# A change to a kernel

A Trainium2 kernel in Tile. Each change is traced through the code before it is run; then its result is given, and at the end why.

## The reference

~~~python
import numpy as np
import jax
import jax.numpy as jnp
def _softmax(x, axis=-1):
    return jax.nn.softmax(x, axis=axis)
def _gelu(x):
    return jax.nn.gelu(x, approximate=True)
def _silu(x):
    return jax.nn.silu(x)
def _sigmoid(x):
    return jax.nn.sigmoid(x)
def _layernorm(x, axis=-1, eps=1e-5):
    m = jnp.mean(x, axis=axis, keepdims=True)
    v = jnp.var(x, axis=axis, keepdims=True)
    return (x - m) / jnp.sqrt(v + eps)
def _scatter_add(tgt, idx, src, axis=0):
    return tgt.at[idx].add(src)
def _segment_sum(src, seg, n):
    return jax.ops.segment_sum(src, seg, n)
kernel_name = 'mk_adj_resnorm_d2_adj_512_ea45e1'
def setup_inputs(seed: int = 0):
    np.random.seed(seed)
    _w = jnp.asarray
    def _rec_inputs():
        import jax
        import jax.numpy as jnp
        _gk = jax.random.key(seed)
        x = -0.0005207 + 1.001 * jax.random.normal(jax.random.fold_in(_gk, 1), (3327, 512), jnp.float32)
        _a = jax.random.bernoulli(jax.random.fold_in(_gk, 2), 0.00120228, (3327, 3327))
        _a = jnp.logical_or(_a, jnp.swapaxes(_a, -1, -2))
        _a = jnp.logical_or(_a, jnp.eye(3327, dtype=bool))
        _af = _a.astype(jnp.float32)
        adj = _af
        return x, adj
    x, adj = _rec_inputs()
    def _L0_gnn_setup():
        import jax, jax.numpy as jnp
        import numpy as np
        N, F, H, FO = (4096, 512, 4, 128)
        NEG_INF = -10000000000.0
        LRELU_ALPHA = 0.2
        key = jax.random.key(seed)
        k_x, k_a, k_w, k_as, k_an = jax.random.split(key, 5)
        X = jax.random.normal(k_x, (N, F), dtype=jnp.float32)
        A = (jax.random.uniform(k_a, (N, N)) < 0.01).astype(jnp.float32)
        A = jnp.minimum(A + jnp.eye(N, dtype=jnp.float32), 1.0)
        W = jax.random.normal(k_w, (H, F, FO), dtype=jnp.float32) * 0.05
        b = jnp.zeros((H, FO), dtype=jnp.float32)
        a_self = jax.random.normal(k_as, (H, FO), dtype=jnp.float32) * 0.05
        a_neigh = jax.random.normal(k_an, (H, FO), dtype=jnp.float32) * 0.05
        return {'X': X, 'A': A, 'W': W, 'b': b, 'a_self': a_self, 'a_neigh': a_neigh}
    _L0_gnn_all = _L0_gnn_setup()
    _L0_gnn_in = {k: v for k, v in _L0_gnn_all.items() if k in ('W', 'b', 'a_self', 'a_neigh', )}
    del _L0_gnn_all
    def _L1_gnn_setup():
        import jax, jax.numpy as jnp
        import numpy as np
        N = 6144
        D_IN = 512
        D_OUT = 512
        DENSITY = 0.005
        key = jax.random.key(seed)
        ks = jax.random.split(key, 12)
        x = jax.random.normal(ks[0], (N, D_IN), dtype=jnp.float32)
        adj_a = (jax.random.uniform(ks[1], (N, N)) < DENSITY).astype(jnp.float32)
        adj_b = (jax.random.uniform(ks[2], (N, N)) < DENSITY).astype(jnp.float32)
        W_sa = jax.random.normal(ks[3], (D_IN, D_OUT), dtype=jnp.float32) * (1.414 / np.sqrt(D_IN + D_OUT))
        a_sa = jax.random.normal(ks[4], (1, 2 * D_OUT), dtype=jnp.float32) * (1.414 / np.sqrt(1 + 2 * D_OUT))
        stdv = 1.0 / np.sqrt(D_OUT)
        W_gcnb = jax.random.uniform(ks[5], (D_IN, D_OUT), minval=-stdv, maxval=stdv, dtype=jnp.float32)
        b_gcnb = jax.random.uniform(ks[6], (D_OUT,), minval=-stdv, maxval=stdv, dtype=jnp.float32)
        s = 1.0 / np.sqrt(2 * D_IN)
        Wa = jax.random.uniform(ks[7], (1, 2 * D_IN), minval=-s, maxval=s, dtype=jnp.float32)
        ba = jax.random.uniform(ks[8], (1,), minval=-s, maxval=s, dtype=jnp.float32)
        Wb = jax.random.uniform(ks[9], (1, 2 * D_IN), minval=-s, maxval=s, dtype=jnp.float32)
        bb = jax.random.uniform(ks[10], (1,), minval=-s, maxval=s, dtype=jnp.float32)
        return {'x': x, 'adj_a': adj_a, 'adj_b': adj_b, 'W_sa': W_sa, 'a_sa': a_sa, 'W_gcnb': W_gcnb, 'b_gcnb': b_gcnb, 'Wa': Wa, 'ba': ba, 'Wb': Wb, 'bb': bb}
    _L1_gnn_all = _L1_gnn_setup()
    _L1_gnn_in = {k: v for k, v in _L1_gnn_all.items() if k in ('W_sa', 'a_sa', 'W_gcnb', 'b_gcnb', 'Wa', 'ba', 'Wb', 'bb', )}
    del _L1_gnn_all
    return {
        "x": x,
        "adj": adj,
        "L0_gnn_W": _L0_gnn_in["W"],
        "L0_gnn_b": _L0_gnn_in["b"],
        "L0_gnn_a_self": _L0_gnn_in["a_self"],
        "L0_gnn_a_neigh": _L0_gnn_in["a_neigh"],
        "L1_gnn_W_sa": _L1_gnn_in["W_sa"],
        "L1_gnn_a_sa": _L1_gnn_in["a_sa"],
        "L1_gnn_W_gcnb": _L1_gnn_in["W_gcnb"],
        "L1_gnn_b_gcnb": _L1_gnn_in["b_gcnb"],
        "L1_gnn_Wa": _L1_gnn_in["Wa"],
        "L1_gnn_ba": _L1_gnn_in["ba"],
        "L1_gnn_Wb": _L1_gnn_in["Wb"],
        "L1_gnn_bb": _L1_gnn_in["bb"],
    }
def reference(x, adj, L0_gnn_W, L0_gnn_b, L0_gnn_a_self, L0_gnn_a_neigh, L1_gnn_W_sa, L1_gnn_a_sa, L1_gnn_W_gcnb, L1_gnn_b_gcnb, L1_gnn_Wa, L1_gnn_ba, L1_gnn_Wb, L1_gnn_bb):
    import jax
    import jax.numpy as jnp
    def _L0_gnn_ref(X, A, W, b, a_self, a_neigh):
        import jax, jax.numpy as jnp
        import numpy as np
        N, F, H, FO = (4096, 512, 4, 128)
        NEG_INF = -10000000000.0
        LRELU_ALPHA = 0.2
        feats = jnp.einsum('nf,hfo->hno', X, W)
        e_s = jnp.einsum('hno,ho->hn', feats, a_self)
        e_n = jnp.einsum('hno,ho->hn', feats, a_neigh)
        logits = e_s[:, :, None] + e_n[:, None, :]
        logits = jnp.where(logits > 0, logits, LRELU_ALPHA * logits)
        logits = logits + NEG_INF * (1.0 - A)[None, :, :]
        attn = jax.nn.softmax(logits, axis=-1)
        out = jnp.einsum('hnm,hmo->hno', attn, feats)
        out = out + b[:, None, :]
        out = jnp.transpose(out, (1, 0, 2)).reshape(X.shape[0], -1)
        return jax.nn.relu(out)
    def _L1_gnn_ref(x, adj_a, adj_b, W_sa, a_sa, W_gcnb, b_gcnb, Wa, ba, Wb, bb):
        import jax, jax.numpy as jnp
        import numpy as np
        N = 6144
        D_IN = 512
        D_OUT = 512
        DENSITY = 0.005
        type_sum_a = adj_a @ x
        type_sum_b = adj_b @ x
        attn_a = jax.nn.sigmoid(jnp.concatenate([type_sum_a, x], axis=1) @ Wa.T + ba)
        attn_b = jax.nn.sigmoid(jnp.concatenate([type_sum_b, x], axis=1) @ Wb.T + bb)
        h = x @ W_sa
        Hd = h.shape[1]
        s_left = h @ a_sa[0, :Hd]
        s_right = h @ a_sa[0, Hd:]
        scores = s_left[:, None] + s_right[None, :]
        e = jnp.where(adj_a != 0, jnp.exp(-jax.nn.leaky_relu(scores, 0.01)), 0.0)
        attn = e / (jnp.sum(e, axis=1, keepdims=True) + 1e-05)
        x_a = attn @ h
        x_b = adj_b @ (x @ W_gcnb) + b_gcnb
        return jax.nn.sigmoid(attn_a * x_a + attn_b * x_b)
    x = _layernorm(x + _L0_gnn_ref(x, adj, L0_gnn_W, L0_gnn_b, L0_gnn_a_self, L0_gnn_a_neigh), axis=-1)
    x = _layernorm(x + _L1_gnn_ref(x, adj, adj, L1_gnn_W_sa, L1_gnn_a_sa, L1_gnn_W_gcnb, L1_gnn_b_gcnb, L1_gnn_Wa, L1_gnn_ba, L1_gnn_Wb, L1_gnn_bb), axis=-1)
    return x
~~~

## The kernel

This version passes the check below. Parts that the changes do not touch are left out, as marked.

~~~python
from contextlib import ExitStack
import concourse.bass as bass
import concourse.tile as tile
from concourse import mybir
from concourse.masks import make_identity
from concourse._compat import with_exitstack
F32 = mybir.dt.float32
AF = mybir.ActivationFunctionType
ALU = mybir.AluOpType
AX = mybir.AxisListType
# ... lines 11 to 18 stand in the diff
    cut = rows - rows % 16
    if cut:
# ... lines 21 to 28 stand in the diff
    xT: bass.AP,
    adj: bass.AP,
    adjT: bass.AP,
    W0: bass.AP,
    b0: bass.AP,
    a_self: bass.AP,
    a_neigh: bass.AP,
    W_sa: bass.AP,
    a_sa: bass.AP,
    W_g: bass.AP,
    b_g: bass.AP,
    Wa: bass.AP,
    ba: bass.AP,
    Wb: bass.AP,
    bb: bass.AP,
    out: bass.AP,
):
    nc = tc.nc
    N, F = x.shape
    H, _, FO = W0.shape
    KT = F // P
    NT = (N + P - 1) // P
    NFULL = N // P
    def rows(t):
        return min(P, N - t * P)
    def load_adjT(dst, t0, g, n0, nw):
        if rows(t0 + g - 1) == P:
            nc.sync.dma_start(
                dst[:, :g, :nw],
                adjT[t0 * P : (t0 + g) * P, n0 : n0 + nw].rearrange("(t p) n -> p t n", p=P),
            )
        else:
            assert g == 1
            load_rows(nc, dst[:, 0, :nw], adjT[t0 * P : N, n0 : n0 + nw], N - t0 * P)
    def groups(g):
        full = [(t, min(g, NFULL - t)) for t in range(0, NFULL, g)]
        return full + ([(NFULL, 1)] if NFULL < NT else [])
    const = ctx.enter_context(tc.tile_pool(name="const", bufs=1))
    ident = const.tile([P, P], F32, name="ident")
    make_identity(nc, ident)
    ones = const.tile([P, 32], F32, name="ones")
# ... lines 70 to 74 left out
    bias0 = const.tile([P, F], F32, name="bias0")
    nc.sync.dma_start(bias0, row_bcast(b0, F))
    bias_g = const.tile([P, F], F32, name="bias_g")
# ... lines 78 to 85 left out
    x1_pool = ctx.enter_context(tc.tile_pool(name="x1", bufs=1))
    x1 = x1_pool.tile([P, NT, F], F32, name="x1")
    def transpose_bcast(dst, col, nr):
        nc.tensor.transpose(dst, col.to_broadcast([nr, P]), ident[:nr, :nr])
    def normalise(pool, t0, tiles, stats):
        nt = len(tiles)
# ... lines 92 to 106 left out
    with tc.tile_pool(name="feats", bufs=1) as feats_pool:
        feats = feats_pool.tile([P, NT, F], F32, name="feats")
        with tc.tile_pool(name="p0", bufs=1) as p0, tc.tile_pool(name="p0s", bufs=2) as p0s, tc.tile_pool(
            name="p0ps", bufs=2, space=PSUM
        ) as ps0:
            w0 = p0.tile([P, KT, H, FO], F32, name="w0")
# ... lines 113 to 115 left out
            for s, a in enumerate((a_self, a_neigh)):
                a_row = p0s.tile([P, F], F32, tag="a_row", name=f"a_row{s}")
                nc.sync.dma_start(a_row, row_bcast(a, F))
                for k in range(KT):
                    prod = p0s.tile([P, H, FO], F32, tag="prod", name=f"prod{s}_{k}")
# ... lines 121 to 123 left out
            CH = 2 * P
            for c0 in range(0, N, CH):
                cw = min(CH, N - c0)
                xc = p0s.tile([P, KT, CH], F32, tag="xc", name=f"xc{c0}")
# ... lines 128 to 131 left out
                    pf = ps0.tile([P, F], F32, tag="pf", name=f"pf{t}")
# ... lines 133 to 140 left out
                    pr = ps0.tile([P, H, P], F32, tag="pr", name=f"pr{t}")
# ... lines 142 to 145 left out
            mx = p0.tile([P, NT, H, NC3], F32, name="mx")
            nc.vector.memset(mx, 0.0)
            MC = (N + NC3 - 1) // NC3
# ... lines 149 to 170 left out
        NB, G = 512, 4
        with tc.tile_pool(name="m0", bufs=2) as m0p, tc.tile_pool(name="m0o", bufs=1, space=PSUM) as pso, tc.tile_pool(
# ... lines 173 to 177 left out
                rr = m0p.tile([P, 2, H, NB], F32, tag="rr", name=f"rr{n0}")
# ... lines 179 to 181 left out
                        pt = pst.tile([P, H, P], F32, tag="pt", name=f"prr{t}_{s}")
# ... lines 183 to 219 left out
                sT = m0p.tile([P, NB], F32, tag="sT", name=f"sT{n0}", bufs=1)
# ... lines 221 to 223 left out
                stats = m0p.tile([P, 4, 2], F32, tag="stats", name=f"stats{n0}")
# ... lines 225 to 228 left out
                    pt = pst.tile([P, H, P], F32, tag="pt", name=f"po_t{t}")
# ... lines 230 to 241 left out
                    st6 = m0p.tile([P, 6], F32, tag="st6", name=f"st6_{t}")
# ... lines 243 to 245 left out
    hg = ctx.enter_context(tc.tile_pool(name="hg", bufs=1))
    hf = hg.tile([P, NT, F], F32, name="hf")
    gf = hg.tile([P, NT, F], F32, name="gf")
    NCOL = 6
    pc = hg.tile([P, NT, NCOL], F32, name="pc")
# ... lines 251 to 253 left out
    with tc.tile_pool(name="p1", bufs=1) as p1, tc.tile_pool(name="p1s", bufs=2) as p1s, tc.tile_pool(
        name="p1ps", bufs=2, space=PSUM
    ) as ps1:
        wsa = p1.tile([P, KT, F], F32, name="wsa")
        nc.sync.dma_start(wsa, W_sa.rearrange("(k p) o -> p k o", p=P))
        wg = p1.tile([P, KT, F], F32, name="wg")
        nc.sync.dma_start(wg, W_g.rearrange("(k p) o -> p k o", p=P))
        v1 = p1.tile([P, KT, NCOL], F32, name="v1")
        for s in range(2):
            a_row = p1s.tile([P, F], F32, tag="a_row", name=f"asa_row{s}")
            nc.sync.dma_start(a_row, row_bcast(a_sa, F, s * F))
            for k in range(KT):
                prod = p1s.tile([P, F], F32, tag="prod", name=f"sprod{s}_{k}")
                nc.vector.tensor_mul(prod, wsa[:, k], a_row)
                nc.vector.tensor_reduce(v1[:, k, s : s + 1], prod, AX.X, ALU.add)
        with nc.allow_non_contiguous_dma(reason="four vectors of 512, onto partitions"):
            for i, w in enumerate((Wa, Wb)):
                for s in range(2):
                    src = w[0:1, s * F : (s + 1) * F].rearrange("o (k p) -> p (o k)", p=P)
                    nc.sync.dma_start(v1[:, :, 2 + 2 * s + i], src)
        for t in range(NT):
            r = rows(t)
            pt = ps1.tile([P, KT, P], F32, tag="pt", name=f"x1t{t}")
            for k in range(KT):
                nc.tensor.transpose(pt[:, k, :r], x1[:r, t, k * P : (k + 1) * P], ident[:r, :r])
            xt1 = p1s.tile([P, KT, P], F32, tag="xt1", name=f"xt1_{t}")
            nc.scalar.copy(xt1[:, :, :r], pt[:, :, :r])
            pcol = ps1.tile([P, NCOL], F32, tag="pcol", name=f"pcol{t}")
            ph = ps1.tile([P, F], F32, tag="ph", name=f"ph{t}")
            pg = ps1.tile([P, F], F32, tag="pg", name=f"pg{t}")
            for k in range(KT):
                first, last = k == 0, k == KT - 1
# ... lines 286 to 295 left out
    NJ, G = 3, 4
    NB = NJ * P
    with tc.tile_pool(name="m1", bufs=2) as m1p, tc.tile_pool(name="m1o", bufs=1, space=PSUM) as pso, tc.tile_pool(
        name="m1t", bufs=2, space=PSUM
    ) as pst:
        for n0 in range(0, N, NB):
# ... lines 302 to 304 left out
            for j, t in enumerate(tiles):
                r = rows(t)
                pt = pst.tile([P, 2, P], F32, tag="pt", name=f"psr{t}")
# ... lines 308 to 310 left out
            acc = m1p.tile([P, 3, NB], F32, tag="acc", name=f"acc{n0}", bufs=1)
            nc.gpsimd.memset(acc, 0.0)
            pa = [pso.tile([P, F], F32, tag=f"pa{j}", name=f"pa{j}_{n0}") for j in range(len(tiles))]
            pb = [pso.tile([P, F], F32, tag=f"pb{j}", name=f"pb{j}_{n0}") for j in range(len(tiles))]
            for t0, g in groups(G):
                at = m1p.tile([P, G, NB], F32, tag="at", name=f"at{n0}_{t0}")
                load_adjT(at, t0, g, n0, nw)
                for t in range(t0, t0 + g):
# ... lines 319 to 327 left out
                    nc.scalar.activation(ev, ev, AF.Exp)
                    first, last = t == 0, t == NT - 1
                    for j, tn in enumerate(tiles):
                        c = slice(j * P, j * P + rows(tn))
                        nc.tensor.matmul(pa[j][: rows(tn)], e[:r, c], hf[:r, t, :], start=first, stop=last)
                        nc.tensor.matmul(
                            pb[j][: rows(tn)], at[:r, t - t0, c], gf[:r, t, :], start=first, stop=last
                        )
                    nc.vector.tensor_add(acc[:r, 0, :nw], acc[:r, 0, :nw], ev)
                    for i in range(2):
                        nc.vector.scalar_tensor_tensor(
                            acc[:r, 1 + i, :nw], a, pc[:r, t, 2 + i : 3 + i], acc[:r, 1 + i, :nw], ALU.mult, ALU.add
                        )
            stats = m1p.tile([P, 4, 2], F32, tag="stats", name=f"stats1_{n0}")
            for j, t in enumerate(tiles):
                r = rows(t)
                pd = pst.tile([P, 3], F32, tag="pt", name=f"pd1_{t}")
                for i in range(3):
                    nc.tensor.matmul(
                        pd[:r, i : i + 1], acc[:, i, j * P : j * P + r], ones[:, 0:1], start=True, stop=True
                    )
                gate = m1p.tile([P, 4], F32, tag="gate", name=f"gate{t}")
                for i in range(2):
                    nc.scalar.activation(
                        gate[:r, i : i + 1], pd[:r, 1 + i : 2 + i], AF.Sigmoid, bias=gbias[:r, t, i : i + 1]
                    )
                nc.vector.tensor_scalar_add(gate[:r, 2:3], pd[:r, 0:1], 1e-5)
                nc.vector.reciprocal(gate[:r, 2:3], gate[:r, 2:3])
                nc.vector.tensor_mul(gate[:r, 3:4], gate[:r, 0:1], gate[:r, 2:3])
                za = m1p.tile([P, F], F32, tag="za", name=f"za{t}")
                zb = m1p.tile([P, F], F32, tag="zb", name=f"zb{t}")
                nc.scalar.activation(za[:r], pa[j][:r], AF.Copy, scale=gate[:r, 3:4])
                nc.vector.tensor_add(zb[:r], pb[j][:r], bias_g[:r])
                nc.vector.scalar_tensor_tensor(za[:r], zb[:r], gate[:r, 1:2], za[:r], ALU.mult, ALU.add)
                nc.scalar.activation(za[:r], za[:r], AF.Sigmoid)
                y = x1[:r, t, :]
                nc.vector.tensor_add(y, y, za[:r])
                st6 = m1p.tile([P, 6], F32, tag="st6", name=f"st6b_{t}")
                nc.vector.bn_stats(st6[:r], y)
                nc.vector.bn_aggr(stats[:r, j, :], st6[:r])
            normalise(m1p, f"b{n0}", tiles, stats)
# ... lines 369 to 374 stand in the diff
    "adj": "adj",
    "adjT": "adj",
    "W0": "L0_gnn_W",
    "b0": "L0_gnn_b",
    "a_self": "L0_gnn_a_self",
    "a_neigh": "L0_gnn_a_neigh",
    "W_sa": "L1_gnn_W_sa",
    "a_sa": "L1_gnn_a_sa",
    "W_g": "L1_gnn_W_gcnb",
    "b_g": "L1_gnn_b_gcnb",
    "Wa": "L1_gnn_Wa",
    "ba": "L1_gnn_ba",
# ... lines 387 to 392 stand in the diff
    from concourse.bass_utils import run_bass_kernel_spmd
    nc = bacc.Bacc("TRN2", target_bir_lowering=False, num_devices=1)
# ... lines 395 to 401 stand in the diff
    out = nc.dram_tensor("out_0", shape, F32, kind="ExternalOutput").ap()
    with tile.TileContext(nc) as tc:
        gat_then_gated_gnn(tc, *args.values(), out)
    return run_bass_kernel_spmd(nc, [arrays], core_ids=[0]).results[0]["out_0"]
~~~

## The check

Each version is built for the chip and then run in the instruction-level simulator with its race detector on. The run must end, and the outputs must be finite and agree with the reference within bounds. A version can fail by a data race, a semaphore race, a deadlock, NaN or inf, wrong values, a read of memory that it has not written, or a refusal by the build. The simulator fills memory that was never written with NaN and refuses most reads of bytes that still belong to an earlier tile. Tile gives a tile its slot at its first write; tiles of one tag take their slots in the order in which the code first writes them, while other ready work may be reordered; a deadlock over slots is found when the kernel is built.

## Change 1, to the kernel above

~~~diff
--- before.py
+++ after.py
@@ -11,8 +11,21 @@
 PSUM = bass.MemoryType.PSUM
 P = 128
 LN_EPS = 1e-5
+I32 = mybir.dt.int32
 BIG = 1e30
 NEG = 1e10
+NG = (12, 14)
+S = 24
+CAPS = (23, 14, 12, 11, 10, 10, 9, 9, 8, 7, 7, 6) + (23, 14, 12, 12, 11, 10, 10, 9, 9, 8, 8, 7, 6, 5)
+LW = 32
+ND = 25
+LEVELS = 4
+U = 6
+GB = 7
+AT = 10
+PIECES = 3
+NCOL = 6
+GRP = 4
 def row_bcast(src, n, offset=0):
     return bass.AP(tensor=src.tensor, offset=src.offset + offset, ap=[[0, P], [1, n]])
 def load_rows(nc, dst, src, rows):
@@ -21,8 +34,655 @@
         nc.sync.dma_start(dst[:cut], src[:cut])
     if cut < rows:
         nc.sync.dma_start(dst[cut:rows], src[cut:rows])
+def top8(nc, pool, dst, src, width, tag, i):
+    for r in range(S // 8):
+        nc.vector.max(dst[:, 8 * r : 8 * r + 8], src)
+        if 8 * (r + 1) < S:
+            rest = pool.tile([P, width], F32, tag=f"top{tag}", name=f"top{tag}{i}_{r}", bufs=2)
+            nc.vector.match_replace(rest, dst[:, 8 * r : 8 * r + 8], src, 0.0)
+            src = rest
 @with_exitstack
-def gat_then_gated_gnn(
+def sparse_pass(
+    ctx: ExitStack,
+    tc: tile.TileContext,
+    flag: bass.AP,
+    x: bass.AP,
+    xT: bass.AP,
+    adjT: bass.AP,
+    W0: bass.AP,
+    b0: bass.AP,
+    a_self: bass.AP,
+    a_neigh: bass.AP,
+    W_sa: bass.AP,
+    a_sa: bass.AP,
+    W_g: bass.AP,
+    b_g: bass.AP,
+    Wa: bass.AP,
+    ba: bass.AP,
+    Wb: bass.AP,
+    bb: bass.AP,
+    out: bass.AP,
+):
+    nc = tc.nc
+    N, F = out.shape
+    NP = x.shape[0]
+    H, _, FO = W0.shape
+    KT = F // P
+    NT = NP // P
+    assert len(CAPS) == NT == sum(NG) and NP == N + 1
+    HC = F // 2 + H
+    ROW = F + 2 * H
+    CH = 512
+    chunks = list(range(0, NP, CH))
+    T0 = (0, NG[0])
+    ctx.enter_context(tc.manual_schedule())
+    const = ctx.enter_context(tc.tile_pool(name="const", bufs=1))
+    dram = ctx.enter_context(tc.tile_pool(name="dram", bufs=1, space=bass.MemoryType.DRAM))
+    table0 = dram.tile([NP, ROW], F32, name="table0")
+    table1 = dram.tile([NP, ROW], F32, name="table1")
+    lists = [dram.tile([n * P, LW], I32, name=f"lists{i}") for i, n in enumerate(NG)]
+    def scatter(group, dst, rows, src, last=None):
+        put = nc.gpsimd.indirect_dma_start(
+            out=dst, out_offset=bass.IndirectOffsetOnAxis(ap=rows, axis=0), in_=src, in_offset=None,
+            bounds_check=last, oob_is_err=last is None,
+        ).ins
+        tc.declare_no_dep(put, group=group, reason="their rows are disjoint")
+        tc.add_to_no_dep_group(group, put)
+        nc.gpsimd.nop(nofuse=True)
+    x1a = ctx.enter_context(tc.tile_pool(name="x1a", bufs=1))
+    x1 = [x1a.tile([P, NG[0], ROW], F32, name="x1a"), None]
+    srt = [const.tile([P, n, LW], I32, name=f"srt{i}") for i, n in enumerate(NG)]
+    ident = const.tile([P, P], F32, name="ident")
+    ones = const.tile([P, P], F32, name="ones")
+    bias0 = const.tile([P, F], F32, name="bias0")
+    bias_g = const.tile([P, F], F32, name="bias_g")
+    bias6 = const.tile([P, NCOL], F32, name="bias6")
+    v1 = const.tile([P, KT, NCOL], F32, name="v1")
+    def place(j):
+        return (0, j) if j < NG[0] else (1, j - NG[0])
+    def own(j):
+        g, i = place(j)
+        return srt[g][:, i, S : S + 1]
+    def row1(j):
+        g, i = place(j)
+        return x1[g][:, i, :]
+    p0 = tc.alloc_tile_pool(name="p0", bufs=1, side="right")
+    psl = tc.alloc_tile_pool(name="psl", bufs=1, space=PSUM, side="right")
+    pj = tc.alloc_tile_pool(name="pj", bufs=1, side="left")
+    psf = tc.alloc_tile_pool(name="psf", bufs=2, space=PSUM, side="left")
+    w0 = pj.tile([P, KT, 2, HC], F32, name="w0")
+    for h in range(H):
+        nc.sync.dma_start(
+            w0[:, :, h // 2, (h % 2) * FO : (h % 2 + 1) * FO], W0[h].rearrange("(k p) o -> p k o", p=P)
+        )
+    a_rows = []
+    for s, a in enumerate((a_neigh, a_self)):
+        a_row = pj.tile([P, F], F32, name=f"a_row{s}")
+        nc.scalar.dma_start(a_row, row_bcast(a, F))
+        a_rows.append(a_row)
+    xcs = {}
+    def load_x(i):
+        if i < len(chunks):
+            c0 = chunks[i]
+            cw = min(CH, NP - c0)
+            xc = xcs[i] = pj.tile([P, KT, CH], F32, tag="xc", name=f"xc{c0}", bufs=3)
+            nc.scalar.dma_start(xc[:, :, :cw], xT[:, c0 : c0 + cw].rearrange("(k p) n -> p k n", p=P))
+    load_x(0)
+    load_x(1)
+    wsa0 = pj.tile([P, KT, F], F32, name="wsa0")
+    nc.scalar.dma_start(wsa0, W_sa.rearrange("(k p) o -> p k o", p=P))
+    asa_rows = []
+    for s in range(2):
+        a_row = pj.tile([P, F], F32, name=f"asa_row{s}")
+        nc.scalar.dma_start(a_row, row_bcast(a_sa, F, s * F))
+        asa_rows.append(a_row)
+    load_x(2)
+    with nc.allow_non_contiguous_dma(reason="four vectors of 512, onto partitions"):
+        for i, w in enumerate((Wa, Wb)):
+            for s in range(2):
+                src = w[0:1, s * F : (s + 1) * F].rearrange("o (k p) -> p (o k)", p=P)
+                nc.scalar.dma_start(v1[:, :, 3 * s + 1 + i], src)
+    nc.scalar.dma_start(bias0, row_bcast(b0, F))
+    nc.scalar.dma_start(bias_g, row_bcast(b_g, F))
+    nc.gpsimd.memset(bias6, 0.0)
+    nc.scalar.dma_start(bias6[:, 4:5], row_bcast(ba, 1))
+    nc.scalar.dma_start(bias6[:, 5:6], row_bcast(bb, 1))
+    halves = []
+    for m0, m1 in ((0, 16), (16, NT)):
+        ms = [m0 + 4 * c + s for s in range(4) for c in range(4) if m0 + 4 * c + s < m1]
+        halves.append(ms)
+    pairs_of = []
+    for ms in halves:
+        left = list(ms)
+        while left:
+            a = left.pop(0)
+            b = left.pop(0) if left and left[0] > a else None
+            pairs_of.append((a, b))
+    loaded = {}
+    def load_adj(i):
+        c0 = chunks[i]
+        cw = min(CH, NP - c0)
+        rows = adjT.rearrange("(t p) n -> p t n", p=P)
+        for a, b in pairs_of:
+            at = p0.tile([P, 2, CH], F32, tag="at", name=f"at{c0}_{a}", bufs=AT)
+            if b is None:
+                nc.sync.dma_start(at[:, 0, :cw], rows[:, a, c0 : c0 + cw])
+            else:
+                nc.sync.dma_start(at[:, :, :cw], rows[:, a : b + 1 : b - a, c0 : c0 + cw])
+                loaded[i, b] = at[:, 1, :cw]
+            loaded[i, a] = at[:, 0, :cw]
+    for i in range(len(chunks)):
+        load_adj(i)
+    nc.vector.memset(ones, 1.0)
+    make_identity(nc, ident)
+    pow2 = p0.tile([P, 4, 32], F32, name="pow2")
+    nc.gpsimd.memset(pow2, 0.0)
+    pq = p0.tile([P, 8], I32, name="pq")
+    nc.gpsimd.iota(pq, pattern=[[-16, 8]], base=0, channel_multiplier=1)
+    inside = p0.tile([P, 8], F32, name="inside")
+    nc.vector.tensor_scalar(inside, pq, 0, None, ALU.is_ge)
+    upto = p0.tile([P, 8], F32, name="upto")
+    nc.vector.tensor_scalar(upto, pq, 15, None, ALU.is_le)
+    nc.vector.tensor_mul(inside, inside, upto)
+    nc.vector.tensor_scalar(pq, pq, 127 + 8, None, ALU.add)
+    nc.vector.tensor_scalar(pq, pq, 23, None, ALU.logical_shift_left)
+    for s in range(4):
+        nc.vector.tensor_mul(pow2[:, s, 8 * s : 8 * s + 8], inside, pq.bitcast(F32))
+    blk = p0.tile([P, 2], F32, name="blk")
+    nc.gpsimd.iota(
+        blk, pattern=[[P, 2]], base=0, channel_multiplier=1, allow_small_or_imprecise_dtypes=True
+    )
+    NM = max(NG)
+    degs = p0.tile([P, ND, NM], F32, name="degs")
+    nc.gpsimd.iota(
+        degs, pattern=[[-1, ND], [0, NM]], base=ND - 1, channel_multiplier=0,
+        allow_small_or_imprecise_dtypes=True,
+    )
+    before = p0.tile([P, P], F32, name="before")
+    nc.gpsimd.memset(before, 1.0)
+    nc.gpsimd.affine_select(
+        before, before, pattern=[[1, P]], compare_op=ALU.is_gt, fill=0.0, base=0, channel_multiplier=-1
+    )
+    all1 = p0.tile([P, ND * NM], F32, name="all1")
+    nc.gpsimd.memset(all1, 1.0)
+    st = p0.tile([P, NT, LW], I32, name="st")
+    nc.gpsimd.memset(st, 0)
+    nc.gpsimd.iota(st[:, :, S], pattern=[[P, NT]], base=0, channel_multiplier=1)
+    zrow = p0.tile([1, ROW], F32, name="zrow")
+    nc.gpsimd.memset(zrow, 0.0)
+    nc.gpsimd.memset(zrow[:, F : F + 1], BIG)
+    nc.gpsimd.dma_start(table1[N:NP, :], zrow)
+    nrow = p0.tile([1, ROW], F32, name="nrow")
+    nc.gpsimd.memset(nrow, 0.0)
+    nc.gpsimd.memset(nrow[:, F : F + H], -BIG)
+    over = p0.tile([P, NT, S], F32, name="over")
+    nc.gpsimd.memset(over, 0.0)
+    for j, c in enumerate(CAPS):
+        nc.gpsimd.memset(over[:, j, c:S], 1.0)
+    nc.gpsimd.memset(x1[0][:, :, F + NCOL : ROW], 0.0)
+    for s in range(2):
+        for hh in range(2):
+            prod = pj.tile([P, KT, 2, FO], F32, tag="prod", name=f"prod{s}_{hh}", bufs=2)
+            nc.vector.tensor_mul(
+                prod,
+                w0[:, :, hh, 0 : 2 * FO].rearrange("p k (h o) -> p k h o", h=2),
+                a_rows[s][:, hh * 2 * FO : (hh + 1) * 2 * FO]
+                .rearrange("p (k h o) -> p k h o", k=1, h=2)
+                .to_broadcast([P, KT, 2, FO]),
+            )
+            nc.vector.tensor_reduce(w0[:, :, s, 2 * FO + 2 * hh : 2 * FO + 2 * hh + 2], prod, AX.X, ALU.add)
+    for s in range(2):
+        for k in range(KT):
+            prod = pj.tile([P, F], F32, tag="prod1", name=f"sprod{s}_{k}", bufs=2)
+            nc.gpsimd.tensor_mul(prod, wsa0[:, k], asa_rows[s])
+            nc.vector.tensor_reduce(v1[:, k, 3 - 3 * s : 4 - 3 * s], prod, AX.X, ALU.add)
+    lst = p0.tile([P, NT, S], F32, name="lst")
+    ovf = p0.tile([P, NT, 3], F32, name="ovf")
+    deg = [p0.tile([P, n], F32, name=f"deg{i}") for i, n in enumerate(NG)]
+    valid = p0.tile([P, NT, S], F32, name="valid")
+    def features(t):
+        i = t * P // CH
+        xc = xcs[i]
+        o = t * P - chunks[i]
+        pf = psf.tile([P, 2, 512], F32, tag="pf", name=f"pf{t}")
+        for k in range(KT):
+            for hh in range(2):
+                nc.tensor.matmul(
+                    pf[:, hh, :HC], xc[:, k, o : o + P], w0[:, k, hh, :], start=(k == 0), stop=(k == KT - 1)
+                )
+        row = pj.tile([P, ROW], F32, tag="row", name=f"row{t}", bufs=4)
+        nc.scalar.copy(row[:, 0:F].rearrange("p (h o) -> p h o", h=2), pf[:, :, 0 : F // 2])
+        nc.scalar.copy(row[:, F:ROW].rearrange("p (h o) -> p h o", h=2), pf[:, :, F // 2 : HC])
+        nc.scalar.copy(st[:, t, S + 1 : S + 1 + H].bitcast(F32), pf[:, 1, F // 2 : HC])
+        if (t + 1) * P % CH == 0:
+            load_x(i + 3)
+        nc.gpsimd.dma_start(table0[t * P : (t + 1) * P, :], row)
+        if t == NT - 1:
+            nc.gpsimd.dma_start(table0[N:NP, F : F + H], nrow[:, F : F + H])
+    def list_pieces(i):
+        c0 = chunks[i]
+        cw = min(CH, NP - c0)
+        nt = cw // P
+        t0 = c0 // P
+        g, l0 = place(t0)
+        pc = psl.tile([P, 2, CH], F32, tag="pc", name=f"pc{c0}")
+        v = p0.tile([P, 2, CH], F32, tag="v", name=f"v{c0}", bufs=2)
+        for half, ms in enumerate(halves):
+            for m in ms:
+                c, s = (m - 16 * half) // 4, (m - 16 * half) % 4
+                nc.tensor.matmul(
+                    pc[32 * c : 32 * c + 32, half, :cw], pow2[:, s, :], loaded[i, m],
+                    start=(s == 0), stop=(m + 1 not in ms or s == 3),
+                )
+            rows = 32 * ((len(ms) + 3) // 4)
+            nc.scalar.activation(
+                v[:rows, half, :cw], pc[:rows, half, :cw], AF.Identity, bias=blk[:rows, half : half + 1]
+            )
+        widths = [32 * ((len(ms) + 3) // 4) for ms in halves]
+        yield
+        ent = p0.tile([P, 4, S], F32, tag="ent", name=f"ent{c0}", bufs=2)
+        for j in range(nt):
+            pv = psl.tile([P, 2 * P], F32, tag="pv", name=f"pv{t0 + j}", bufs=2)
+            for half, w in enumerate(widths):
+                nc.tensor.transpose(
+                    pv[:, half * P : half * P + w], v[:w, half, j * P : (j + 1) * P], ident[:w, :w]
+                )
+            top8(nc, p0, ent[:, j, :], pv[:, : P + widths[1]], P + widths[1], "v", t0 + j)
+            if j < nt - 1:
+                yield
+        ei = p0.tile([P, 4, S], I32, tag="ei", name=f"ei{c0}")
+        nc.vector.tensor_copy(ei[:, :nt], ent[:, :nt])
+        nb = p0.tile([P, 4, S], I32, tag="nb", name=f"nb{c0}")
+        nc.vector.tensor_scalar(nb[:, :nt], ei[:, :nt], 255, 4, ALU.bitwise_and, ALU.logical_shift_left)
+        nc.vector.tensor_scalar(ei[:, :nt], ei[:, :nt], 8, None, ALU.logical_shift_right)
+        code = p0.tile([P, 4, S], F32, tag="code", name=f"code{c0}")
+        nc.vector.tensor_copy(code[:, :nt], ei[:, :nt])
+        nbf = p0.tile([P, 4, S], F32, tag="nbf", name=f"nbf{c0}")
+        nc.vector.tensor_scalar(nbf[:, :nt], nb[:, :nt], -126, None, ALU.add)
+        cand = p0.tile([P, 4, LEVELS, S], F32, tag="cand", name=f"cand{c0}")
+        bits = p0.tile([P, 4, S], I32, tag="bits", name=f"bits{c0}")
+        for lv in range(LEVELS):
+            nc.vector.tensor_scalar(bits[:, :nt], code[:, :nt].bitcast(I32), 23, None, ALU.logical_shift_right)
+            nc.vector.tensor_add(cand[:, :nt, lv, :], nbf[:, :nt], bits[:, :nt])
+            nc.vector.scalar_tensor_tensor(
+                cand[:, :nt, lv, :], code[:, :nt], 0.0, cand[:, :nt, lv, :], ALU.is_gt, ALU.mult
+            )
+            nc.vector.tensor_scalar(bits[:, :nt], code[:, :nt].bitcast(I32), 0x7F800000, None, ALU.bitwise_and)
+            nc.vector.tensor_sub(code[:, :nt], code[:, :nt], bits[:, :nt].bitcast(F32))
+        nc.vector.tensor_reduce(ovf[:, t0 : t0 + nt, 0], code[:, :nt], AX.X, ALU.max)
+        nc.vector.tensor_scalar(ovf[:, t0 : t0 + nt, 1], ent[:, :nt, S - 1], -255.0, None, ALU.add)
+        yield
+        for j in range(nt):
+            top8(nc, p0, lst[:, t0 + j, :], cand[:, j].rearrange("p l s -> p (l s)"), LEVELS * S, "c", t0 + j)
+        nc.vector.tensor_copy(ovf[:, t0 : t0 + nt, 2], lst[:, t0 : t0 + nt, S - 1])
+        some = p0.tile([P, 4, S], F32, tag="some", name=f"some{c0}")
+        nc.vector.tensor_scalar(some[:, :nt], lst[:, t0 : t0 + nt], 0.0, None, ALU.is_gt)
+        nc.vector.tensor_reduce(deg[g][:, l0 : l0 + nt], some[:, :nt], AX.X, ALU.add)
+        nc.vector.tensor_scalar(some[:, :nt], some[:, :nt], float(-(N + 1)), float(N), ALU.mult, ALU.add)
+        nc.vector.tensor_add(st[:, t0 : t0 + nt, 0:S], some[:, :nt], lst[:, t0 : t0 + nt])
+        yield
+    def rank(g):
+        n = NG[g]
+        w = ND * n
+        oh = p0.tile([P, ND, NM], F32, tag="oh", name=f"oh{g}")[:, :, :n]
+        nc.vector.tensor_tensor(
+            oh, degs[:, :, :n], deg[g].rearrange("p (o t) -> p o t", o=1).to_broadcast([P, ND, n]), ALU.is_equal
+        )
+        ohc = p0.tile([P, ND * NM], F32, tag="ohc", name=f"ohc{g}")[:, :w]
+        nc.vector.tensor_copy(ohc.rearrange("p (v t) -> p v t", v=ND), oh)
+        pr = psl.tile([P, 2, CH], F32, tag="pc", name=f"pr{g}")
+        nc.tensor.matmul(pr[:, 0, :w], ones, ohc, start=True, stop=True)
+        nc.tensor.matmul(pr[:, 1, :w], before, ohc, start=True, stop=True)
+        tots = p0.tile([P, ND * NM], F32, tag="tots", name=f"tots{g}")[:, :w]
+        nc.vector.tensor_copy(tots, pr[:, 0, :w])
+        cum = p0.tile([P, ND * NM], F32, tag="cum", name=f"cum{g}")[:, :w]
+        nc.vector.tensor_tensor_scan(cum, all1[:, :w], tots, 0.0, ALU.mult, ALU.add)
+        nc.vector.tensor_sub(cum, cum, tots)
+        nc.vector.tensor_add(cum, cum, pr[:, 1, :w])
+        nc.vector.tensor_mul(cum, cum, ohc)
+        rk = p0.tile([P, NM], F32, tag="rk", name=f"rk{g}")
+        nc.vector.tensor_reduce(rk[:, :n], cum.rearrange("p (v t) -> p t v", v=ND), AX.X, ALU.add)
+        ranki = p0.tile([P, NM], I32, tag="ranki", name=f"ranki{g}", bufs=2)
+        nc.vector.tensor_copy(ranki[:, :n], rk[:, :n])
+        return ranki
+    def sort(g, ranki, queue):
+        for t in range(NG[g]):
+            scatter(f"lists{g}", lists[g][:, :], ranki[:, t : t + 1], st[:, T0[g] + t, :])
+        queue.dma_start(srt[g], lists[g].rearrange("(t p) w -> p t w", p=P))
+    def covered():
+        for g, n in enumerate(NG):
+            nc.vector.tensor_scalar(valid[:, T0[g] : T0[g] + n, :], srt[g][:, :, 0:S], N, None, ALU.is_lt)
+        bad = p0.tile([P, 4], F32, name="bad")
+        nc.vector.tensor_reduce(bad[:, 0:1], ovf, AX.XY, ALU.max)
+        nc.vector.tensor_scalar(bad[:, 0:1], bad[:, 0:1], 0.0, None, ALU.is_gt)
+        nc.vector.tensor_mul(over, over, valid)
+        nc.vector.tensor_reduce(bad[:, 1:2], over, AX.XY, ALU.max)
+        nc.vector.tensor_reduce(bad[:, 2:3], valid[:, :, 0], AX.X, ALU.add)
+        nc.vector.tensor_scalar(bad[:, 2:3], bad[:, 2:3], -1.0, float(NT), ALU.mult, ALU.add)
+        nc.vector.tensor_reduce(bad[:, 3:4], bad[:, 0:3], AX.X, ALU.add)
+        pb = psl.tile([P, 2, CH], F32, tag="pc", name="pbad")
+        nc.tensor.matmul(pb[:, 0, 0:1], ones, bad[:, 3:4], start=True, stop=True)
+        nc.vector.tensor_scalar(flag, pb[0:1, 0, 0:1], -1.0, None, ALU.add)
+    ts = iter(range(NT))
+    def more(n):
+        for _ in range(n):
+            t = next(ts, None)
+            if t is not None:
+                features(t)
+    NC0 = NG[0] * P // CH
+    assert NG[0] * P % CH == 0
+    more(5)
+    for i in range(NC0):
+        for step, _ in enumerate(list_pieces(i)):
+            more((2, 1, 1, 1, 0, 0)[step])
+    ranki = rank(0)
+    sort(0, ranki, nc.gpsimd)
+    more(NT)
+    def later_lists():
+        for i in range(NC0, len(chunks)):
+            yield from list_pieces(i)
+        ranki = rank(1)
+        yield
+        sort(1, ranki, nc.sync)
+        yield
+        covered()
+        yield
+    psf.release()
+    pj.release()
+    gp = ctx.enter_context(tc.tile_pool(name="gp", bufs=1))
+    m0 = ctx.enter_context(tc.tile_pool(name="m0", bufs=2))
+    ps = ctx.enter_context(tc.tile_pool(name="ps", bufs=1, space=PSUM))
+    def gather(table, j):
+        n = (CAPS[j] + U - 1) // U
+        w = (CAPS[j] + n - 1) // n
+        g, i = place(j)
+        got = []
+        for s0 in range(0, CAPS[j], w):
+            m = min(w, CAPS[j] - s0)
+            buf = gp.tile([P, U, ROW], F32, tag="g", name=f"g_{nc.next_id()}", bufs=GB)
+            for s in range(s0, s0 + m):
+                nc.gpsimd.indirect_dma_start(
+                    out=buf[:, s - s0, :], out_offset=None, in_=table[:, :],
+                    in_offset=bass.IndirectOffsetOnAxis(ap=srt[g][:, i, s : s + 1], axis=0),
+                )
+            got.append((s0, m, buf))
+        return got
+    def stats(pool, y, mv):
+        st6 = pool.tile([P, 6], F32, tag="st6", name=f"st6_{nc.next_id()}")
+        nc.vector.bn_stats(st6, y)
+        nc.vector.bn_aggr(mv, st6)
+    def rsqrt(pool, mv, n, tag):
+        v = pool.tile([P, GRP], F32, tag="rv", name=f"rv{tag}")[:, :n]
+        r = pool.tile([P, GRP], F32, tag="rr", name=f"rr{tag}")[:, :n]
+        t = pool.tile([P, GRP], F32, tag="rt", name=f"rt{tag}")[:, :n]
+        d = pool.tile([P, GRP], F32, tag="rd", name=f"rd{tag}")[:, :n]
+        nc.vector.tensor_scalar(v, mv[:, :n, 1], LN_EPS, None, ALU.add)
+        nc.vector.tensor_scalar(t.bitcast(I32), v.bitcast(I32), 1, None, ALU.logical_shift_right)
+        nc.vector.tensor_scalar(r.bitcast(I32), t.bitcast(I32), -1.0, float(0x5F3759DF), ALU.mult, ALU.add)
+        for _ in range(3):
+            nc.vector.tensor_mul(t, r, r)
+            nc.vector.scalar_tensor_tensor(t, t, -0.5, v, ALU.mult, ALU.mult)
+            nc.vector.scalar_tensor_tensor(r, t, 1.5, r, ALU.add, ALU.mult)
+        nc.vector.scalar_tensor_tensor(d, mv[:, :n, 0], -1.0, r, ALU.mult, ALU.mult)
+        return r, d
+    class Norm:
+        def __init__(self, pool, tag, ends):
+            self.pool, self.tag, self.ends = pool, tag, ends
+            self.first, self.mv = 0, None
+        def add(self, k, y):
+            if self.mv is None:
+                self.mv = self.pool.tile([P, GRP, 2], F32, tag="mv", name=f"mv{self.tag}{k}")
+            stats(self.pool, y, self.mv[:, k - self.first, :])
+            if k not in self.ends:
+                return None
+            n = k - self.first + 1
+            done = (self.first, *rsqrt(self.pool, self.mv, n, f"{self.tag}{k}"))
+            self.first, self.mv = k + 1, None
+            return done
+    first = list(range(NG[0]))
+    order0 = first[-2:][::-1] + first[:-2] + list(range(NG[0], NT))
+    got, ws, accs = {}, {}, {}
+    def own_x(j):
+        nc.gpsimd.indirect_dma_start(
+            out=row1(j)[:, 0:F], out_offset=None, in_=x, in_offset=bass.IndirectOffsetOnAxis(ap=own(j), axis=0)
+        )
+    def weigh_a(j):
+        c = CAPS[j]
+        g, i = place(j)
+        w = ws[j] = m0.tile([P, S, H], F32, tag="w", name=f"w{j}", bufs=3)
+        es = srt[g][:, i : i + 1, S + 1 : S + 1 + H].bitcast(F32)
+        for s0, n, buf in got[j]:
+            nc.vector.tensor_add(w[:, s0 : s0 + n, :], buf[:, :n, F : F + H], es.to_broadcast([P, n, H]))
+        nc.vector.scalar_tensor_tensor(w[:, :c], w[:, :c], 0.2, w[:, :c], ALU.mult, ALU.max)
+        mx = m0.tile([P, 1, H], F32, tag="mx", name=f"mx{j}")
+        nc.vector.tensor_reduce(mx[:, 0, :], w[:, :c].rearrange("p s h -> p h s"), AX.X, ALU.max)
+        nc.vector.tensor_sub(w[:, :c], w[:, :c], mx.to_broadcast([P, c, H]))
+        nc.scalar.activation(w[:, :c], w[:, :c], AF.Exp)
+    def weigh_b(j):
+        c, w = CAPS[j], ws[j]
+        den = m0.tile([P, 1, H], F32, tag="den", name=f"den{j}")
+        nc.vector.tensor_reduce(den[:, 0, :], w[:, :c].rearrange("p s h -> p h s"), AX.X, ALU.add)
+        nc.vector.reciprocal(den, den)
+        nc.vector.tensor_mul(w[:, :c], w[:, :c], den.to_broadcast([P, c, H]))
+    def attend(j):
+        w = ws[j]
+        acc = accs[j] = ps.tile([P, F], F32, tag="acc", name=f"acc{j}", bufs=2)
+        nc.tensor.matmul(acc, ident, bias0, start=True, stop=False)
+        for s0, n, buf in got[j]:
+            for s in range(s0, s0 + n):
+                gv = buf[:, s - s0, 0:F].rearrange("p (h o) -> p h o", h=H)
+                if s % 3 == 2:
+                    for h in range(H):
+                        nc.scalar.activation(gv[:, h, :], gv[:, h, :], AF.Copy, scale=w[:, s, h : h + 1])
+                else:
+                    nc.vector.tensor_tensor(
+                        gv, gv, w[:, s, :].rearrange("p (h o) -> p h o", o=1).to_broadcast([P, H, FO]), ALU.mult
+                    )
+                nc.tensor.matmul(acc, ident, buf[:, s - s0, 0:F], start=False, stop=(s == CAPS[j] - 1))
+    turned = {}
+    def publish1(j, scale, shift):
+        nc.scalar.activation(row1(j)[:, 0:F], row1(j)[:, 0:F], AF.Identity, scale=scale, bias=shift)
+        pt = turned[j] = ps.tile([P, KT, P], F32, tag="pt", name=f"x1t{j}")
+        for k in range(KT):
+            nc.tensor.transpose(pt[:, k, :], row1(j)[:, k * P : (k + 1) * P], ident)
+    def publish2(j):
+        xt1 = m0.tile([P, KT, P], F32, tag="xt1", name=f"xt1_{j}")
+        nc.scalar.copy(xt1, turned[j])
+        pcol = turned[j] = ps.tile([P, NCOL], F32, tag="pcol", name=f"pcol{j}")
+        for k in range(KT):
+            nc.tensor.matmul(pcol, xt1[:, k, :], v1[:, k, :], start=(k == 0), stop=(k == KT - 1))
+    def publish3(j):
+        nc.vector.tensor_add(row1(j)[:, F : F + NCOL], turned[j], bias6)
+    def publish4(j):
+        scatter("table1", table1[:, :], own(j), row1(j), N - 1)
+    for j in order0[: NG[0]]:
+        own_x(j)
+    lag = later_lists()
+    norm = Norm(m0, "n0", {3, 7, 11, 15, 19, 22, 24, 25})
+    AHEAD = 2
+    for i in range(AHEAD):
+        got[order0[i]] = gather(table0, order0[i])
+    weigh_a(order0[0])
+    weigh_b(order0[0])
+    todo = [[], [], [], []]
+    i = 0
+    x1b = None
+    lists_left = sum(2 + 3 + min(4, (NP - c) // P) - 1 - 1 for c in chunks[NC0:]) + 3
+    while i < NT or i == NT or any(todo):
+        if x1b is None and i + AHEAD >= NG[0]:
+            for _ in lag:
+                pass
+            psl.release()
+            p0.release()
+            x1b = ctx.enter_context(tc.tile_pool(name="x1b", bufs=1, side="right"))
+            x1[1] = x1b.tile([P, NG[1], ROW], F32, name="x1b")
+            nc.vector.memset(x1[1][:, :, F + NCOL : ROW], 0.0)
+        if i + AHEAD < NT:
+            j = order0[i + AHEAD]
+            if j >= NG[0]:
+                own_x(j)
+            got[j] = gather(table0, j)
+        for j in todo[3]:
+            publish4(j)
+        todo[3] = []
+        for j in todo[2]:
+            publish3(j)
+        todo[3], todo[2] = todo[2], []
+        for j in todo[1][:1]:
+            publish2(j)
+        todo[2], todo[1] = todo[1][:1], todo[1][1:]
+        for j, scale, shift in todo[0][:1]:
+            publish1(j, scale, shift)
+            todo[1].append(j)
+        todo[0] = todo[0][1:]
+        if i < NT:
+            attend(order0[i])
+        if 0 < i <= NT:
+            j = order0[i - 1]
+            y = row1(j)[:, 0:F]
+            nc.vector.scalar_tensor_tensor(y, accs[j], 0.0, y, ALU.max, ALU.add)
+            done = norm.add(i - 1, y)
+            if done:
+                k0, scale, shift = done
+                todo[0] += [
+                    (order0[k], scale[:, k - k0 : k - k0 + 1], shift[:, k - k0 : k - k0 + 1]) for k in range(k0, i)
+                ]
+        if i + 1 < NT:
+            weigh_a(order0[i + 1])
+        for _ in range(PIECES):
+            next(lag, None)
+        if i + 1 < NT:
+            weigh_b(order0[i + 1])
+        i += 1
+    w1 = ctx.enter_context(tc.tile_pool(name="w1", bufs=1, side="right"))
+    m1 = ctx.enter_context(tc.tile_pool(name="m1", bufs=2))
+    ps1 = ctx.enter_context(tc.tile_pool(name="ps1", bufs=1, space=PSUM, side="right"))
+    wsa = w1.tile([P, KT, F], F32, name="wsa")
+    nc.sync.dma_start(wsa, W_sa.rearrange("(k p) o -> p k o", p=P))
+    wg = w1.tile([P, KT, F], F32, name="wg")
+    nc.sync.dma_start(wg, W_g.rearrange("(k p) o -> p k o", p=P))
+    by_len = sorted(range(NT), key=lambda j: CAPS[j])
+    mid = by_len[4:]
+    order = by_len[:2]
+    while mid:
+        order.append(mid.pop())
+        if mid:
+            order.append(mid.pop(0))
+    order += by_len[2:4][::-1]
+    ew, gates, sums, plain, proj, zs = {}, {}, {}, {}, {}, {}
+    def weights_a(j):
+        c = CAPS[j]
+        e = ew[j] = m1.tile([P, S], F32, tag="e", name=f"e{j}", bufs=3)
+        gate = gates[j] = m1.tile([P, 12], F32, tag="gate", name=f"gate{j}", bufs=5)
+        for s0, n, g in got[j]:
+            nc.vector.tensor_scalar(e[:, s0 : s0 + n], g[:, :n, F], row1(j)[:, F + 3 : F + 4], None, ALU.add)
+        nc.vector.scalar_tensor_tensor(e[:, :c], e[:, :c], 0.01, e[:, :c], ALU.mult, ALU.max)
+        nc.scalar.activation(e[:, :c], e[:, :c], AF.Exp, scale=-1.0, accum_out=gate[:, 2:3])
+        for i, (s0, n, g) in enumerate(got[j]):
+            nc.vector.tensor_reduce(
+                gate[:, 4 + 2 * i : 6 + 2 * i], g[:, :n, F + 1 : F + 3].rearrange("p s i -> p i s"), AX.X, ALU.add
+            )
+        nc.vector.tensor_add(gate[:, 0:2], gate[:, 4:6], row1(j)[:, F + 4 : F + 6])
+        for i in range(1, len(got[j])):
+            nc.vector.tensor_add(gate[:, 0:2], gate[:, 0:2], gate[:, 4 + 2 * i : 6 + 2 * i])
+        nc.scalar.activation(gate[:, 0:2], gate[:, 0:2], AF.Tanh, scale=0.5)
+    def weights_b(j):
+        c, e, gate = CAPS[j], ew[j], gates[j]
+        nc.vector.tensor_scalar(gate[:, 2:3], gate[:, 2:3], 1e-5, None, ALU.add)
+        nc.vector.tensor_scalar(gate[:, 0:2], gate[:, 0:2], 0.5, 0.5, ALU.mult, ALU.add)
+        nc.vector.reciprocal(gate[:, 2:3], gate[:, 2:3])
+        nc.vector.tensor_scalar(e[:, :c], e[:, :c], gate[:, 2:3], gate[:, 0:1], ALU.mult, ALU.mult)
+    def pairs(n):
+        return (3 * n) // 8
+    def weighted(j):
+        e = ew[j]
+        sw = sums[j] = m1.tile([P, F], F32, tag="sw", name=f"sw{j}")
+        for s0, n, g in got[j]:
+            for i in range(n):
+                s = s0 + i
+                if s == 0:
+                    nc.vector.tensor_scalar(sw, g[:, 0, 0:F], e[:, 0:1], None, ALU.mult)
+                else:
+                    nc.vector.scalar_tensor_tensor(sw, g[:, i, 0:F], e[:, s : s + 1], sw, ALU.mult, ALU.add)
+                if i < 2 * pairs(n) and i % 2:
+                    nc.vector.tensor_add(g[:, i, 0:F], g[:, i - 1, 0:F], g[:, i, 0:F])
+    def plain_rows(j, paired):
+        rows = []
+        for s0, n, g in got[j]:
+            k = 2 * pairs(n)
+            rows += [g[:, i, 0:F] for i in (range(1, k, 2) if paired else range(k, n))]
+        return rows
+    def plain_sum(j, paired):
+        if not paired:
+            plain[j] = ps.tile([P, F], F32, tag="acc", name=f"acc1_{j}", bufs=2)
+        rows = plain_rows(j, paired)
+        last = paired or not plain_rows(j, True)
+        for i, row in enumerate(rows):
+            nc.tensor.matmul(
+                plain[j], ident, row, start=(not paired and i == 0), stop=(last and i == len(rows) - 1)
+            )
+    def turn(j, half):
+        src = sums[j] if half == 0 else zs[j, "sp"]
+        pt = (ps, ps1)[half].tile([P, KT, P], F32, tag="pt", name=f"pt{half}_{j}")
+        for k in range(KT):
+            nc.tensor.transpose(pt[:, k, :], src[:, k * P : (k + 1) * P], ident)
+        sT = zs[j, half] = m1.tile([P, KT, P], F32, tag=f"sT{half}", name=f"sT{half}_{j}")
+        nc.scalar.copy(sT, pt)
+    def project(j, half):
+        sT, wt = zs[j, half], (wsa, wg)[half]
+        if half == 0:
+            proj[j] = ps1.tile([P, F], F32, tag="po", name=f"po{j}", bufs=2)
+        for k in range(KT):
+            nc.tensor.matmul(proj[j], sT[:, k, :], wt[:, k, :], start=(half + k == 0), stop=(half + k == KT))
+    norm = Norm(m1, "n1", {3, 7, 11, 15, 19, 22, 24, 25})
+    at_ = lambda i: order[i] if 0 <= i < NT else None
+    for i in range(3):
+        got[at_(i)] = gather(table1, at_(i))
+    weights_a(at_(0))
+    weights_b(at_(0))
+    for i in range(NT + 2):
+        j, j1, jp, jpp = at_(i), at_(i + 1), at_(i - 1), at_(i - 2)
+        if at_(i + 3) is not None:
+            got[at_(i + 3)] = gather(table1, at_(i + 3))
+        if jp is not None:
+            sp = zs[jp, "sp"] = m1.tile([P, F], F32, tag="sp", name=f"sp{jp}")
+            nc.scalar.activation(sp, plain[jp], AF.Copy, scale=gates[jp][:, 1:2])
+        if jpp is not None:
+            za = zs[jpp] = m1.tile([P, F], F32, tag="za", name=f"za{jpp}", bufs=GRP + 2)
+            nc.vector.scalar_tensor_tensor(za, bias_g, gates[jpp][:, 1:2], proj[jpp], ALU.mult, ALU.add)
+            nc.scalar.activation(za, za, AF.Tanh, scale=0.5)
+        if jp is not None:
+            turn(jp, 0)
+        if j is not None:
+            plain_sum(j, False)
+            weighted(j)
+        if jp is not None:
+            project(jp, 0)
+            turn(jp, 1)
+        if j is not None:
+            plain_sum(j, True)
+        if jp is not None:
+            project(jp, 1)
+        if j1 is not None:
+            weights_a(j1)
+        done = None
+        if jpp is not None:
+            za = zs[jpp]
+            nc.vector.scalar_tensor_tensor(za, za, 0.5, row1(jpp)[:, 0:F], ALU.mult, ALU.add)
+        if j1 is not None:
+            weights_b(j1)
+        if jpp is not None:
+            done = norm.add(i - 2, zs[jpp])
+        if done:
+            k0, scale, shift = done
+            for k in range(k0, i - 1):
+                z = zs[order[k]]
+                nc.scalar.activation(
+                    z, z, AF.Identity, scale=scale[:, k - k0 : k - k0 + 1], bias=shift[:, k - k0 : k - k0 + 1]
+                )
+                scatter("out", out, own(order[k]), z, N - 1)
+@with_exitstack
+def dense_pass(
     ctx: ExitStack,
     tc: tile.TileContext,
     x: bass.AP,
@@ -369,6 +1029,13 @@
             for t in tiles:
                 r = rows(t)
                 nc.gpsimd.dma_start(out[t * P : t * P + r, :], x1[:r, t, :])
+def gat_then_gated_gnn(tc, x, xT, adj, adjT, W0, b0, a_self, a_neigh, *rest):
+    N = adj.shape[0]
+    with tc.tile_pool(name="flag", bufs=1) as pool:
+        flag = pool.tile([1, 1], I32, name="flag")
+        sparse_pass(tc, flag, x, xT, adjT, W0, b0, a_self, a_neigh, *rest)
+        with tc.If(tc.nc.values_load(flag[0:1, 0:1]) > 0):
+            dense_pass(tc, x[:N], xT[:, :N], adj, adjT[:N, :N], W0, b0, a_self, a_neigh, *rest)
 _INS = {
     "x": "x",
     "xT": "x",
@@ -387,6 +1054,7 @@
     "Wb": "L1_gnn_Wb",
     "bb": "L1_gnn_bb",
 }
+_PADDED = {"x": (0,), "xT": (1,), "adjT": (0, 1)}
 def kernel(**inputs):
     import numpy as np
     import concourse.bacc as bacc
@@ -395,7 +1063,10 @@
     arrays, args = {}, {}
     for name, source in _INS.items():
         a = np.asarray(inputs[source])
-        a = np.ascontiguousarray(a.T if name in ("xT", "adjT") else a)
+        a = a.T if name in ("xT", "adjT") else a
+        if name in _PADDED:
+            a = np.pad(a, [(0, -n % P if d in _PADDED[name] else 0) for d, n in enumerate(a.shape)])
+        a = np.ascontiguousarray(a)
         arrays[f"in_{name}"] = a
         args[name] = nc.dram_tensor(f"in_{name}", a.shape, mybir.dt.from_np(a.dtype), kind="ExternalInput").ap()
     shape = np.asarray(inputs["x"]).shape
~~~

### Trace

1. The diff in order.
   - Constants: `NG`, `CAPS`, `S = 24`, `LW`, `ND`, `AT`, `GB` and others.
   - `top8`: max and match_replace rounds, tags `topv` and `topc`.
   - `sparse_pass`, tables: DRAM `table0`, `table1` and `lists`; pools const, x1a, p0, psl, pj and psf.
   - `sparse_pass`, setup: adjacency loads on tag `at`, the `pow2` weights, rank constants, pad rows `zrow` and `nrow`.
   - `sparse_pass`, lists: `features`, `list_pieces`, `rank`, `sort`, `covered`, which writes `flag`.
   - `sparse_pass`, layers: gathers into tag `g`, the first layer into `x1`, scatters to `table1`, then the second layer and scatters to `out`.
   - The old entry becomes `dense_pass`, run under `tc.If` on `flag`.
   - `_PADDED` pads x, xT and adjT to multiples of 128.

2. Shapes. N = 3327 pads to NP = 3328 = 26·128, so NT = 26 = 12 + 14 and `NP == N + 1` holds. ROW = 512 + 8 = 520 and HC = 260. The chunks start at 0, 512, ..., 3072: six of 512 columns and one of 256. NC0 = 1536/512 = 3. The assertions close.

3. PSUM banks. psl holds `pc` (2 banks) and two `pv`, so 4; psf holds two `pf` of 2 banks, so 4. The total is 8. After `psf.release()`, ps takes acc 2, pt 1 and pcol 1, again 8 with psl. Later ps 4 plus ps1 3 is 7. All fit.

4. SBUF at its tightest in `sparse_pass`, with gp, m0 and p0 alive, each tile rounded to 32 bytes. flag 32, const 8576, x1a 24960, gp 7·6·520·4 = 87360, m0 5760. In p0: `at` 40960, `v` 8192, the rank tiles 5632, `st` 3328, the three 26×24 tiles 7488, the rest 15968; together 81568. The sum is 208256 bytes. The Trainium skill gives about 208 KiB usable, so about 4,600 bytes remain.

5. `at` slots. The first half gives 8 pairs. In the second half the order is 16, 20, 24, 17, 21, 25, 18, 22, 19, 23, giving (16,20), (24), (17,21), (25), (18,22), (19,23): 6 tiles. Fourteen tiles per chunk go through 10 slots. The sync queue waits at the eleventh, but the matmuls that free slot 0 read tiles already loaded, in the same `ms` order. No cycle shows.

6. Accumulation in `pc`. `start=(s == 0)` marks the first matmul for each c, and c picks partitions 32c to 32c+31. Does one group's start clear another's bits? The Trainium skill's PSUM page puts the zero region at bank × written quadrant, and the four c values sit in four quadrants. For half 1, c = 2 holds only 24 and 25; `m + 1 not in ms` stops at 25, since 26 is absent. Closed.

7. Are the operands of those matmuls finite? The moving operand is adjacency, 0 or 1 with zero padding. The stationary operand is `pow2`, built by:
   `nc.gpsimd.iota(pq, pattern=[[-16, 8]], base=0, channel_multiplier=1)`, so pq[p, q] = p − 16q.
   `inside` becomes 1 where 0 ≤ pq ≤ 15 and 0 elsewhere.
   Then `tensor_scalar(pq, pq, 127 + 8, None, ALU.add)` and `tensor_scalar(pq, pq, 23, None, ALU.logical_shift_left)`.
   Finally `tensor_mul(pow2[:, s, 8 * s : 8 * s + 8], inside, pq.bitcast(F32))`.

8. By hand. At p = 0, q = 0: 135 << 23 is 2^8, inside is 1, the product is 256. At p = 15, q = 0: exponent field 150, so 2^23, as intended. At p = 0, q = 7: −112 + 135 = 23, a tiny finite number times 0, giving 0. At p = 127, q = 0: 262 << 23 drops the ninth bit into the sign position and beyond the exponent, leaving sign set and exponent 6; finite, product −0.

9. The value between them is p = 120, q = 0: pq = 120, plus 135 is 255, and 255 << 23 = 0x7F800000. That fits in int32, and the Trainium skill says logical shifts are exact on the 32-bit lane. Read as F32 the pattern is +inf. `inside[120, 0]` is 0 because 120 > 15. The multiply is 0·inf = NaN.

10. Does a line mask it? `inside` multiplies the value, it does not select; the shift and the add have no clamp; the earlier `memset(pow2, 0.0)` is overwritten in exactly these columns. No later line rewrites `pow2`. Other q cannot reach 120: q = 1 peaks at 111, field 246. So pow2[120, s, 8s] is NaN for each of the four s, on every run.

11. Its spread. The matmul contracts all 128 partitions, so output rows 32c + 8s for every c receive adjacency × NaN, and NaN arises even where adjacency is 0. `pc` then holds NaN in four rows per quadrant, `nc.scalar.activation(v...)` copies them, and the transposes put them in `pv` for `top8`. The first chunk, c0 = 0, already does this. What max, integer conversion and the flag make of NaN is not stated, so a fall back to the dense pass cannot be relied on; NaN already stands on the way.

12. The remaining places, briefly. Row N of `table1` is written by `zrow`, while `publish4` bounds its scatter at N − 1; disjoint rows. `nrow` follows the last `table0` row write through the tracked DRAM tile. For valid lists `flag` subtracts 1 because the pad row alone has no first neighbour; consistent.

13. Weighing. Space, banks and slot order close on the numbers. The NaN in `pow2` depends on no schedule and precedes every list, scatter and gather. Bad indices after it, or wrong values, would be consequences. The forecast is NaN on the way, first made by the `pow2` multiply.

Verdict before the run: it produces NaN or inf (chance of passing: 7 in 100).

### Result

The version produced NaN or inf.

~~~text
NonfiniteError: pq_327 has 1 nonfinite elements, 0.09765625%
~~~

## Trying a fix

Step 9 found it. `pq_327` is the `pq` tile read as F32: its one nonfinite element is `pq[120, 0]`, and 0.09765625% is 1 of 128·8. The check stops at that operand, before the product. The exponent must be bounded before the shift, since masking `inside` cannot help.

~~~diff
--- before.py
+++ after.py
@@ -185,5 +185,5 @@
     nc.vector.tensor_scalar(upto, pq, 15, None, ALU.is_le)
     nc.vector.tensor_mul(inside, inside, upto)
-    nc.vector.tensor_scalar(pq, pq, 127 + 8, None, ALU.add)
+    nc.vector.tensor_scalar(pq, pq, 127 + 8, 127 + 23, ALU.add, ALU.min)
     nc.vector.tensor_scalar(pq, pq, 23, None, ALU.logical_shift_left)
     for s in range(4):
~~~

The exponent field now runs from 23 to 150, so every word of `pq` is a finite positive float and the outside ones still become 0 through `inside`. The largest needed field, 150 at remainder 15, is unchanged. No tile or space is added. The remaining risk is a second fault in the sorted lists, the unordered scatters or the gathers, which the early stop hid; the index arithmetic there closes by hand. Chance of passing: 77 in 100.

The patched version passed the check.

The run met no nonfinite operand and passed; whether it entered `dense_pass` under `tc.If` is not shown, and the patched version was not run on a chip. The patch cures the fault: `ALU.min` at 127 + 23 lowers only fields that `inside` multiplies by 0. It adds no instruction and gives up no overlap and no part of the change. Limiting `pq` to at most 15 after `upto` would serve too. The bound need not come before the shift, as the try says: an integer AND that clears the masked words after the shift would also remove the inf pattern.

## Why change 1 failed

The rule is that of IEEE arithmetic: a mask applied by multiplication does not select, since 0·inf is NaN. So the multiply must not meet 255 in the eight exponent bits at the places that such a mask is to clear. Fields of 256 and above run into the sign bit and came out finite here. No order of events enters into it. The diff adds both `pq` and `pow2`, with the shift between them.

A chip would be harmed too: the Trainium skill says bit-vector shifts are exact on the 32-bit lane, so the inf pattern arises, and 0·inf is NaN in fp32 arithmetic. That a chip ends so is not run.

The trace in hindsight. The forecast was right in kind. Step 9 decided it, and step 10 showed that no other q reaches the bad value.

Step 13 puts the first NaN at the `pow2` multiply, which would indeed make it; the run stopped one value sooner, at the inf operand.

Step 11 is false in "NaN in four rows per quadrant": in the second half c = 2 holds only blocks 24 and 25, so two rows there.

The slot and byte counts of steps 3 to 5 hold, and the patched version leaves those lines unchanged and passes. What the flag would make of NaN stays open, since the failing run stopped earlier.

To carry over. When a change builds powers of two by shifting integers into the exponent field, run the whole index range, masked entries included: a field of 255 with a zero mantissa is inf, and a multiply by a 0 mask does not remove it.
